# A change to a kernel

A Trainium2 kernel in raw Bass. Each change is traced through the code before it is run; then its result is given, and at the end why.

## The inputs

The reference program's inputs, by name, type and shape:

~~~text
x: float32 [8, 128, 512]
ctx_4096: float32 [8, 128, 512]
mask_BxSxS2_bk0: bool [8, 128, 128]
mask_BxSxS2_ff0: float32 [8, 128, 128]
L0_xattn_position_bias: float32 [32, 128, 128]
L0_xattn_ln_weight: float32 [512]
L0_xattn_w_q: float32 [4096, 512]
L0_xattn_w_k: float32 [4096, 512]
L0_xattn_w_v: float32 [4096, 512]
L0_xattn_w_out: float32 [512, 4096]
L0_ffn_W_org: float32 [512, 512]
L0_ffn_lora_down: float32 [8, 512, 64]
L0_ffn_lora_up: float32 [8, 64, 512]
L0_ffn_lora_keys: float32 [8, 128]
L0_ffn_Wq: float32 [128, 512]
L1_xattn_Wq: float32 [512, 512]
L1_xattn_Wk: float32 [512, 128]
L1_xattn_Wv: float32 [512, 128]
L1_xattn_Wo: float32 [512, 512]
L1_ffn_Wq: float32 [64, 512]
L1_ffn_Wr: float32 [48, 64]
L1_ffn_aux_keys: float32 [128, 64]
L1_ffn_aux_values: float32 [128, 512]
L1_ffn_Wvd: float32 [32, 512]
L1_ffn_Wvu: float32 [512, 32]
L1_ffn_Wu1: float32 [128, 512]
L1_ffn_bu1: float32 [128]
L1_ffn_Wu2: float32 [1, 128]
L1_ffn_bu2: float32 [1]
L1_ffn_gate_w1: float32 []
L1_ffn_gate_bias: float32 []
L1_ffn_log_rel: float32 [128]
L2_xattn_conv_w: float32 [1, 2, 7]
L2_xattn_bn_gamma: float32 [1]
L2_xattn_bn_beta: float32 [1]
L2_ffn_W_base: float32 [512, 512]
L2_ffn_b_base: float32 [512]
L2_ffn_W_router: float32 [8, 512]
L2_ffn_lora_A: float32 [8, 16, 512]
L2_ffn_lora_B: float32 [8, 512, 16]
L3_xattn_wq: float32 [512, 4096]
L3_xattn_wk: float32 [512, 1024]
L3_xattn_wv: float32 [512, 1024]
L3_xattn_wo: float32 [4096, 512]
L3_ffn_route_w: float32 [8, 512]
L3_ffn_A: float32 [8, 16, 512]
L3_ffn_Bw: float32 [8, 512, 16]
~~~

## The kernel

This version passes the check below. Parts that the changes do not touch are left out, as marked.

~~~python
import numpy as np
import concourse.bass as bass
from concourse import mybir
from contextlib import ExitStack
F32 = mybir.dt.float32
F32R = mybir.dt.float32r
U8 = mybir.dt.uint8
ALU = mybir.AluOpType
ACT = mybir.ActivationFunctionType
AX = mybir.AxisListType
P = 128
B = 8
D = 512
# ... lines 14 to 43 left out
        self.bank = [ctx.enter_context(nc.psum_tensor(f"bank{n}", [P, 512], F32)) for n in range(8)]
# ... lines 45 to 78 left out
def norm_stage(core, xn, xt, loads, act_first=None, pool_then=None, act_then=None, dve_then=None):
# ... lines 80 to 151 left out
def l0_attention(core, dram):
    nc, x, bank = core.nc, core.x, core.bank
    with ExitStack() as ctx:
# ... lines 155 to 207 left out
        def ring_at(t, what):
            first = isinstance(t, int) and t == 0
            return PER * t + OFFSET[what] + (8 if first and what == "qk1" else 0)
# ... lines 211 to 220 left out
        with nc.Block() as block:
# ... lines 222 to 344 left out
            def _(pe):
                def project(at, bk, w, n_w, src, n):
                    wait(pe, ring_drained, at - 3)
                    part = slice(n * HALF, (n + 1) * HALF)
                    for c in range(DC):
                        mm = product(pe, bank[bk][:, :], [w[s][:, n_w, c, :] for s in range(2)],
                                     [src[s][:, c, part] for s in range(2)], c == 0, c == DC - 1)
                    mm.then_inc(ring_full, 1)
                def value_bank(at, bk, m):
                    wait(pe, ring_drained, at - 3)
                    for b in (2 * m, 2 * m + 1):
                        for c in range(DC):
                            mm = product(pe, bank[bk][:, (b % 2) * 2 * P:(b % 2 + 1) * 2 * P],
# ... lines 358 to 371 left out
                def scores(h, needed):
                    pe.wait_ge(ring_drained, needed)
# ... lines 374 to 404 left out
                def step(t, j, at, project_next, weigh_last):
                    h = 4 * t + j
                    v = v_a if j in (1, 2) else v_b
                    w = w_qk[(j + 1) % 2]
                    scores(h, own_qk(t, j) + 4)
                    if weigh_last:
                        transpose_probs(h - 1, (j + 1) % 2)
                    if project_next:
                        project(at, 0, w, 0, qin, 0)
                    if weigh_last:
                        weigh_values(h - 1, v, (j + 1) % 2)
                    if project_next:
                        project(at + 1, 1, w, 0, qin, 1)
                        project(at + 2, 2, w, 1, cin, 0)
                        project(at + 3, 3, w, 1, cin, 1)
# ... lines 420 to 444 left out
                def turn(t, first, last):
                    pe.wait_ge(qk_ready[1], 2 * t + 1)
                    step(t, 0, ring_at(t, "qk1"), True, not first)
# ... lines 448 to 450 left out
                    step(t, 1, ring_at(t, "qk2"), True, True)
                    project_v(2 * t + 1, ring_at(t, "v_b"))
                    pe.wait_ge(qk_ready[1], 2 * t + 2)
                    step(t, 2, ring_at(t, "qk3"), True, True)
# ... lines 455 to 457 left out
                    step(t, 3, ring_at(t, "qk0"), not last, True)
# ... lines 459 to 543 left out
            def _(dve):
# ... lines 545 to 566 left out
                def drain(at, bk, dst):
                    dve.wait_ge(ring_full, at + 1)
                    dve.tensor_copy(dst, bank[bk][:, :].rearrange("p (b n) -> p b n", b=dst.shape[1])
                                    if len(dst.shape) == 3 else bank[bk][:, :]).then_inc(ring_drained, 1)
                def drain_half(at, bk, dst, n):
                    drain(at, bk, dst[:, n * HALF:(n + 1) * HALF])
# ... lines 573 to 610 left out
                def step(t, j, at, drain_next, weigh_last):
                    h = 4 * t + j
                    add_bias(h, j % 2)
                    if weigh_last:
                        copy_probs(h - 1)
                    if drain_next:
                        drain_half(at, 0, q, 0)
                    if weigh_last:
                        heads_low(h - 1, (j + 1) % 2)
                    if drain_next:
                        drain_half(at + 1, 1, q, 1)
                    normalise(h, j % 2)
                    if drain_next:
                        drain_half(at + 2, 2, k, 0)
                        drain_half(at + 3, 3, k, 1)
# ... lines 626 to 684 left out
                def turn(t, first, last):
                    step(t, 0, ring_at(t, "qk1"), True, not first)
                    add_and_rank(ring_at(t, "out_b"), 2 * t, not first)
                    step(t, 1, ring_at(t, "qk2"), True, True)
                    values_and_rank(ring_at(t, "v_b"), v_b, 2 * t, True)
                    step(t, 2, ring_at(t, "qk3"), True, True)
# ... lines 691 to 693 left out
                    step(t, 3, ring_at(t, "qk0"), not last, True)
# ... lines 695 to 703 left out
def l0_ffn(core, dram):
    nc, x, bank = core.nc, core.x, core.bank
    E, R, EC = 8, 64, 4
    with ExitStack() as ctx:
# ... lines 708 to 711 left out
        w_q, keys = pair("w_q", [P, DC, P]), sb("keys", [P, E])
# ... lines 713 to 724 left out
        pieces = [("L0f_wq", w_q, 0, DC, P)]
# ... lines 726 to 757 left out
        with nc.Block() as block:
# ... lines 759 to 771 left out
            def _(pe):
# ... lines 773 to 780 left out
                for half in range(2):
                    for c in range(DC):
                        mm = product(pe, bank[half][:, :], [w_q[s][:, c, :] for s in range(2)],
# ... lines 784 to 869 left out
def l1_attention(core, dram):
    nc, x, bank = core.nc, core.x, core.bank
    KV, G, HD = L1_GROUPS, L1_QUERIES, L1_DIM
# ... lines 873 to 876 left out
    with ExitStack() as ctx:
# ... lines 878 to 881 left out
        w_q, w_o = pair("w_q", [P, DC, D]), pair("w_o", [P, G, D])
# ... lines 883 to 894 left out
        a, at = sb("a", [P, G, KV, HD]), pair("at", [P, G, P])
# ... lines 896 to 912 left out
        with nc.Block() as block:
# ... lines 914 to 920 left out
            def _(pool):
# ... lines 922 to 932 left out
                for n, w in enumerate((w_q, w_o)):
# ... lines 934 to 957 left out
            def _(pe):
# ... lines 959 to 983 left out
                for half in range(2):
                    pe.wait_ge(core.xt_copied, B * n_norm + (half + 1) * BH)
                    for g in range(G):
                        for c in range(DC):
                            mm = product(pe, q_bank(half, g)[:, :], [w_q[s][:, c, g * P:(g + 1) * P] for s in range(2)],
# ... lines 989 to 1059 left out
            def _(act):
                act.wait_ge(raw_loaded, 16)
                act.activation(w_q[0][:, :, :], raw[:, :, :], ACT.Copy).then_inc(w_hi, 1)
# ... lines 1063 to 1097 left out
            def _(dve):
# ... lines 1099 to 1141 left out
                def divide(b, g):
                    bk = bank[6][:, 0:KV * (HD + 1)].rearrange("p (n d) -> p n d", d=HD + 1)
                    dve.wait_ge(a_full, G * b + g + 1)
                    dve.reciprocal(inv[:, :], bk[:, :, HD]).then_inc(inv_done, 1)
                    dve.wait_ge(inv_done, G * b + g + 1)
                    dve.tensor_tensor(a[:, g, :, :], bk[:, :, 0:HD], wide(inv).to_broadcast([P, KV, HD]), ALU.mult
# ... lines 1148 to 1184 left out
def l1_ffn(core, dram):
    nc, x, bank = core.nc, core.x, core.bank
    BOT, RD, SLOTS, TOPK, VB = 64, 48, P, 8, 32
# ... lines 1188 to 1190 left out
    with ExitStack() as ctx:
# ... lines 1192 to 1194 left out
        w_q, w_r, keys = sb("w_q", [P, DC, BOT]), sb("w_r", [BOT, RD]), sb("keys", [BOT, SLOTS])
# ... lines 1196 to 1208 left out
        names = (("L1f_wq", w_q), ("L1f_wr", w_r), ("L1f_keys", keys), ("L1f_values", values), ("L1f_wvd", w_vd),
# ... lines 1210 to 1227 left out
        with nc.Block() as block:
# ... lines 1229 to 1234 left out
            def _(pe):
                pe.wait_ge(loaded, 16 * len(names))
                for half in range(2):
                    part = slice(half * HALF, (half + 1) * HALF)
                    for c in range(DC):
                        mm = product(pe, bank[half][0:BOT, :], [w_q[:, c, :]], [xt[:, c, part]], c == 0, c == DC - 1)
# ... lines 1241 to 1398 left out
def l2_attention(core, dram):
    nc, x, bank = core.nc, core.x, core.bank
# ... lines 1401 to 1404 left out
    with ExitStack() as ctx:
# ... lines 1406 to 1421 left out
        step = sem("step")
# ... lines 1423 to 1431 left out
        with nc.Block() as block:
# ... lines 1433 to 1498 left out
            def _(dve):
                steps = [0]
                def mark(instruction):
                    steps[0] += 1
                    instruction.then_inc(step, 1)
                def settle():
                    dve.wait_ge(step, steps[0])
# ... lines 1506 to 1574 left out
def routed_ffn(core, dram, name, top_k, softmax, base, scaling, out=None):
    nc, x, bank = core.nc, core.x, core.bank
    E, R = 8, 16
    with ExitStack() as ctx:
# ... lines 1579 to 1583 left out
        before = sb("before", [P, 1, E, E])
# ... lines 1585 to 1587 left out
        if out is None:
# ... lines 1589 to 1591 left out
        def loads(sp):
# ... lines 1593 to 1597 left out
            if out is None:
                sp.dma_start(ctx_raw[:, :, :], dram["ctx_t"]).then_inc(ctx_loaded, 16)
        norm_stage(core, xn, xt, loads)
        a_full, a_read, step, exp_in, exp_out = sem("a_full"), sem("a_read"), sem("step"), sem("exp_in"), sem("exp_out")
# ... lines 1602 to 1605 left out
        with nc.Block() as block:
            if out is not None:
# ... lines 1608 to 1615 left out
            def _(pool):
# ... lines 1617 to 1624 left out
                if out is None:
# ... lines 1626 to 1663 left out
            def _(act):
                if out is None:
# ... lines 1666 to 1675 left out
            def _(dve):
                steps = [0]
                def then(instruction):
                    steps[0] += 1
                    instruction.then_inc(step, 1)
                    dve.wait_ge(step, steps[0])
# ... lines 1682 to 1695 left out
                dve.tensor_tensor(wide[:, :, :, :], other, own, ALU.is_gt).then_inc(step, 1)
                dve.tensor_tensor(wide2[:, :, :, :], other, own, ALU.is_equal).then_inc(step, 1)
                steps[0] += 2
                dve.wait_ge(step, steps[0])
# ... lines 1700 to 1719 left out
                for b in range(B):
                    dve.wait_ge(o_full, b + 1)
                    dve.tensor_tensor(x[:, b, :], x[:, b, :], bank[4 + b % 4][:, :], ALU.add).then_inc(o_read, 1)
                    if out is None:
# ... lines 1724 to 1729 left out
def l3_attention(core, dram):
    nc, x, bank = core.nc, core.x, core.bank
    GROUPS, G = 8, 4
    HP = P // 2
    SCALE = 1.0 / float(np.sqrt(P))
    with ExitStack() as ctx:
# ... lines 1736 to 1741 left out
        w_q = [pair("w_q0", [P, 2, DC, P]), pair("w_q1", [P, 2, DC, P])]
# ... lines 1743 to 1749 left out
        def first_high(act):
            act.wait_ge(q_loaded, 32)
            act.activation(w_q[0][0][:, :, :, :], raw_q[:, :, :, :], ACT.Copy).then_inc(q_hi, 1)
            act.wait_ge(kv_loaded, 16)
            act.activation(w_kv[0][:, :, :, :], raw_kv[:, :, :, :], ACT.Copy).then_inc(kv_hi, 1)
        def first_low(pool):
            pool.wait_ge(q_hi, 1)
            pool.tensor_tensor(w_q[0][1][:, :, :, :], raw_q[:, :, :, :], as_f32(w_q[0][0][:, :, :, :]), ALU.subtract
# ... lines 1758 to 1764 left out
        q = [sb("q0", [P, T]), sb("q1", [P, T])]
# ... lines 1766 to 1782 left out
        v_full, v_act, v_dve = sem("v_full"), sem("v_act"), sem("v_dve")
# ... lines 1784 to 1786 left out
        OFFSET = {"q1": 0, "v": 2, "out23a": 4, "q2": 8, "out23b": 10, "q3": 14, "out01a": 16, "q0": 20, "k": 22,
                  "out01b": 24}
        MISSING = {"q1": 8, "v": 8, "q2": 4}
        def ring_at(g, what):
            first = isinstance(g, int) and g == 0
            return 4 + PER * g - 8 + OFFSET[what] + (MISSING.get(what, 0) if first else 0)
        OUT_LAST = ring_at(N - 1, "q0")
        def rope_at(g, what):
            return 4 + 10 * g + {"q1": 0, "q2": 2, "q3": 4, "q0": 6, "k": 8}[what]
# ... lines 1796 to 1800 left out
        with nc.Block() as block:
# ... lines 1802 to 1824 left out
            def _(pool):
# ... lines 1826 to 1837 left out
                    rotate(0, ring, dst, free)
                    rotate(1, ring, dst, free)
                rotate_both(0, q[0], 0)
                rotate_both(2, k, 0)
                split_low(1, raw_q, w_q[1], q_hi, q_ready)
                def turn(g, first, last):
                    h = G * g
                    rotate_both(ring_at(g, "q1"), q[1], 2 * h)
                    if not last:
                        split_low(g + 1, raw_kv, w_kv, kv_hi, kv_ready)
                    rotate_both(ring_at(g, "q2"), q[0], 2 * h + 2)
                    split_low(2 * g, raw_o, w_o, o_hi, o_ready)
                    if not last:
                        split_low(2 * g + 2, raw_q, w_q[0], q_hi, q_ready)
                    rotate_both(ring_at(g, "q3"), q[1], 2 * h + 4)
                    if not last:
                        rotate_both(ring_at(g, "q0"), q[0], 2 * h + 6)
                        rotate_both(ring_at(g, "k"), k, 2 * h + 8)
                    split_low(2 * g + 1, raw_o, w_o, o_hi, o_ready)
                    if not last:
                        split_low(2 * g + 3, raw_q, w_q[1], q_hi, q_ready)
                turns(turn, pool)
            @block.tensor
            def _(pe):
                def project(n, at, bk, w, n_w, src):
                    wait(pe, ring_drained, at + n - 3)
                    part = slice(n * HALF, (n + 1) * HALF)
                    for c in range(DC):
                        mm = product(pe, bank[bk + n][:, :], [w[s][:, n_w, c, :] for s in range(2)],
                                     [src[s][:, c, part] for s in range(2)], c == 0, c == DC - 1)
                    mm.then_inc(ring_full, 1)
                def project_both(at, bk, w, n_w, src):
                    project(0, at, bk, w, n_w, src)
                    project(1, at, bk, w, n_w, src)
                def transpose_values(g):
                    pe.wait_ge(ring_drained, ring_at(g, "v") + 2)
                    wait(pe, h_drained, 2 * G * g)
                    for half in range(2):
                        for y in range(BH):
                            b = half * BH + y
                            mm = pe.transpose(bank[6 + half][:, y * P:(y + 1) * P], vt[:, b * P:(b + 1) * P],
                                              core.ident[:, :])
                        mm.then_inc(v_full, 1)
                def scores(h, j, needed):
                    pe.wait_ge(rotated, needed)
                    wait(pe, scores_read, 2 * h)
                    for half in range(2):
                        for y in range(BH):
                            t = slice((half * BH + y) * P, (half * BH + y + 1) * P)
                            mm = product(pe, bank[4 + half][:, y * P:(y + 1) * P], [q[j % 2][:, t]], [k[:, t]], True,
                                         True)
                        mm.then_inc(scores_full, 1)
                def transpose_probs(h, j):
                    pe.wait_ge(probs_ready, h + 1)
                    wait(pe, h_drained, 2 * h)
                    for half in range(2):
                        for y in range(BH):
                            mm = pe.transpose(bank[6 + half][:, y * P:(y + 1) * P], probs[j % 2][:, half * BH + y, :],
                                              core.ident[:, :])
                        mm.then_inc(t_full, 1)
                def weigh_values(h):
                    for half in range(2):
                        pe.wait_ge((t_act, t_dve)[half], h + 1)
                        for y in range(BH):
                            b = half * BH + y
                            mm = product(pe, bank[6 + half][:, y * P:(y + 1) * P], [v[:, b, :]], [probs_t[:, b, :]],
                                         True, True)
                        mm.then_inc(h_full, 1)
                def project_out(u, s, at, batches, first_bank):
                    pe.wait_ge(o_ready, u + 1)
                    pe.wait_ge(h_drained, 4 * u + 4)
                    for n, b in enumerate(batches):
                        wait(pe, ring_drained, at + n - 3)
                        for j in range(2):
                            mm = product(pe, bank[(first_bank + n) % 4][:, :],
                                         [heads[s][t][:, j, b * P:(b + 1) * P] for t in range(2)],
                                         [w_o[t][:, j, :] for t in range(2)], j == 0, j == 1)
                        mm.then_inc(ring_full, 1)
                pe.wait_ge(q_ready, 1)
                project_both(0, 0, w_q[0], 0, qin)
# ... lines 1918 to 1929 stand in the diff
                        project(1, at, bk, w, n_w, qin)
                def turn(g, first, last):
                    step(G * g, 0, rope_at(g, "q1"), ring_at(g, "q1"), 0, w_q[0], 1, True, not first)
                    for n in range(2):
                        project(n, ring_at(g, "v"), 2, w_kv, 1, cin)
                    if not first:
# ... lines 1936 to 1944 stand in the diff
                    project_out(2 * g, 0, ring_at(g, "out01a"), range(BH), 0)
                    if not last:
                        pe.wait_ge(q_ready, 2 * g + 3)
                    step(G * g + 3, 3, rope_at(g, "q3") + 2, ring_at(g, "q0"), 0, w_q[0], 0, not last, True)
                    if not last:
                        pe.wait_ge(kv_ready, g + 2)
                        project_both(ring_at(g, "k"), 2, w_kv, 0, cin)
                    project_out(2 * g, 0, ring_at(g, "out01b") - (4 if last else 0), range(BH, B), 0)
                turns(turn, pe)
                transpose_probs(G * N - 1, 3)
                weigh_values(G * N - 1)
                project_out(2 * N - 1, 1, OUT_LAST + 4, range(B), 0)
            @block.scalar
            def _(act):
                def exps(h, j):
                    act.wait_ge(top_ready, h + 1)
                    wait(act, inv_done, h)
                    for b in range(B):
                        act.activation(probs[j % 2][:, b, :], probs[j % 2][:, b, :], ACT.Exp, bias=top[:, b:b + 1],
                                       accum_out=row_sum[:, b:b + 1]).then_inc(exp_done, 1)
                def split_high(n, raw, w, loaded, per, hi, free):
                    act.wait_ge(loaded, per * (n + 1))
                    wait(act, ring_full, free)
                    sl = tuple(slice(None) for _ in raw.shape)
                    act.activation(w[0][sl], raw[sl], ACT.Copy).then_inc(hi, 1)
                def copy_probs(h):
                    act.wait_ge(t_full, 2 * h + 1)
                    act.activation(probs_t[:, 0:BH, :], bank[6][:, :].rearrange("p (b n) -> p b n", b=BH), ACT.Copy
                                   ).then_inc(t_act, 1)
                def heads_high(h, j):
                    for half in range(2):
                        act.wait_ge(h_full, 2 * h + half + 1)
                        act.activation(heads[j // 2][0][:, j % 2, half * HALF:(half + 1) * HALF], bank[6 + half][:, :],
                                       ACT.Copy).then_inc(h_hi, 1)
                split_high(1, raw_q, w_q[1], q_loaded, 32, q_hi, 0)
                def turn(g, first, last):
                    h = G * g
                    if not first:
                        copy_probs(h - 1)
                    exps(h, 0)
                    if not first:
                        wait(act, ring_full, ring_at(g - 1, "out01b") + 4)
                        heads_high(h - 1, 3)
                    if not last:
                        split_high(g + 1, raw_kv, w_kv, kv_loaded, 16, kv_hi, ring_at(g, "v") + 2)
                        split_high(2 * g + 2, raw_q, w_q[0], q_loaded, 32, q_hi, ring_at(g, "q1") + 2)
                    act.wait_ge(v_full, 2 * g + 1)
                    act.activation(v[:, 0:BH, :], bank[6][:, :].rearrange("p (b n) -> p b n", b=BH), ACT.Copy
                                   ).then_inc(v_act, 1)
                    copy_probs(h)
                    exps(h + 1, 1)
                    heads_high(h, 0)
                    split_high(2 * g, raw_o, w_o, o_loaded, 16, o_hi, 0 if first else ring_at(g, "out23b") + 4)
                    copy_probs(h + 1)
                    exps(h + 2, 2)
                    heads_high(h + 1, 1)
                    copy_probs(h + 2)
                    exps(h + 3, 3)
                    heads_high(h + 2, 2)
                    if not last:
                        split_high(2 * g + 3, raw_q, w_q[1], q_loaded, 32, q_hi, ring_at(g, "q3") + 2)
                    split_high(2 * g + 1, raw_o, w_o, o_loaded, 16, o_hi,
                               ring_at(g, "out01b") + 4 - (4 if last else 0))
                turns(turn, act)
                copy_probs(G * N - 1)
                heads_high(G * N - 1, 3)
            @block.vector
            def _(dve):
                def mask_scores(h, j):
                    wait(dve, t_full, 2 * (h - 1))
                    for half in range(2):
                        part = slice(half * BH, (half + 1) * BH)
                        dve.wait_ge(scores_full, 2 * h + half + 1)
                        dve.scalar_tensor_tensor(probs[j % 2][:, part, :],
                                                 bank[4 + half][:, :].rearrange("p (b n) -> p b n", b=BH), SCALE,
                                                 mask[:, part, :], ALU.mult, ALU.add).then_inc(scores_read, 1)
                    dve.wait_ge(scores_read, 2 * h + 2)
                    wait(dve, exp_done, B * h)
                    dve.tensor_reduce(top[:, :], probs[j % 2][:, :, :], AX.X, ALU.max).then_inc(top_raw, 1)
                    dve.wait_ge(top_raw, h + 1)
# ... lines 2025 to 2032 left out
                def rotate(n, ring, at, bk):
                    table = lambda part, n: rope[part, n:n + 1, :].to_broadcast([part.stop - part.start, BH, P])
                    low, high, whole = slice(0, HP), slice(HP, P), slice(0, P)
                    src = bank[bk + n][:, :].rearrange("p (b t) -> p b t", b=BH)
# ... lines 2037 to 2068 left out
                def step(h, j, ring, at, bk, rotate_next, weigh_last):
                    mask_scores(h, j)
                    if weigh_last:
                        copy_probs(h - 1)
                    if rotate_next:
                        rotate(0, ring, at, bk)
                    if weigh_last:
                        heads_low(h - 1, (j + 3) % 4)
                    if rotate_next:
                        rotate(1, ring, at, bk)
                    normalise(h, j)
                def turn(g, first, last):
                    step(G * g, 0, ring_at(g, "q1"), rope_at(g, "q1"), 0, True, not first)
# ... lines 2082 to 2087 left out
                    dve.tensor_copy(v[:, BH:B, :], bank[7][:, :].rearrange("p (b n) -> p b n", b=BH)
                                    ).then_inc(v_dve, 1)
                    step(G * g + 1, 1, ring_at(g, "q2"), rope_at(g, "q2"), 0, True, True)
                    if not first:
                        add_out(ring_at(g, "out23b"), range(BH, B), 2)
                    step(G * g + 2, 2, ring_at(g, "q3"), rope_at(g, "q3"), 2, True, True)
                    add_out(ring_at(g, "out01a"), range(BH), 0)
                    step(G * g + 3, 3, ring_at(g, "q0"), rope_at(g, "q0"), 0, not last, True)
                    if not last:
                        for n in range(2):
                            rotate(n, ring_at(g, "k"), rope_at(g, "k"), 2)
# ... lines 2099 to 2106 left out
        core = Core(nc, ctx)
# ... lines 2108 to 2181 left out
~~~

## The check

Each version is built for the chip and then run in the instruction-level simulator with its race detector on. The run must end, and the outputs must be finite and agree with the reference within bounds. A version can fail by a data race, a semaphore race, a deadlock, NaN or inf, wrong values, a read of memory that it has not written, or a refusal by the build. The simulator fills memory that was never written with NaN and refuses most reads of bytes that still belong to an earlier tile. The race detector takes semaphore waits and drains, with what follows from them, as order. Queue order serves between TensorE's matmuls and transposes, except in the row-tile case below; on another engine it does not order a compute instruction's write after an earlier compute instruction's read, whatever the distance. It also counts as data races, when nothing orders them, two engines on one PSUM bank and 32-partition quadrant, reads included; two matmuls from different row tiles of one tiling mode into one bank and quadrant; and two Pool instructions in which different Q7 cores both read or both write the same 16 partitions, the cores being counted from each operand's start partition. A wait on an engine's compute instruction covers its earlier compute instructions. Most reads of SBUF or PSUM bytes last written under another tensor's name are refused, padding included.

## Change 1, to the kernel above

~~~diff
--- before.py
+++ after.py
@@ -1918,12 +1918,15 @@
                 pe.wait_ge(kv_ready, 1)
                 pe.wait_ge(core.ctx2_split, DC)
                 project_both(2, 2, w_kv, 0, cin)
-                def step(h, j, needed, at, bk, w, n_w, project_next, weigh_last):
+                def step(h, j, needed, at, bk, w, n_w, project_next, weigh_last, new_values=None):
                     scores(h, j, needed)
                     if weigh_last:
                         transpose_probs(h - 1, j + 3)
                     if project_next:
                         project(0, at, bk, w, n_w, qin)
+                    if new_values is not None:
+                        pe.wait_ge(v_act, new_values + 1)
+                        pe.wait_ge(v_dve, new_values + 1)
                     if weigh_last:
                         weigh_values(h - 1)
                     if project_next:
@@ -1936,9 +1939,7 @@
                         project_out(2 * g - 1, 1, ring_at(g, "out23a"), range(BH), 0)
                     transpose_values(g)
                     pe.wait_ge(q_ready, 2 * g + 2)
-                    pe.wait_ge(v_act, g + 1)
-                    pe.wait_ge(v_dve, g + 1)
-                    step(G * g + 1, 1, rope_at(g, "q1") + 2, ring_at(g, "q2"), 0, w_q[1], 0, True, True)
+                    step(G * g + 1, 1, rope_at(g, "q1") + 2, ring_at(g, "q2"), 0, w_q[1], 0, True, True, g)
                     if not first:
                         project_out(2 * g - 1, 1, ring_at(g, "out23b"), range(BH, B), 2)
                     step(G * g + 2, 2, rope_at(g, "q2") + 2, ring_at(g, "q3"), 2, w_q[1], 1, True, True)
~~~

### Trace

1. Hunk 1 gives PE's `step` a parameter `new_values=None`. When it is set, `v_act` and `v_dve` are awaited after `project(0, ...)` and before `weigh_values(h - 1)`. Hunk 2 removes both waits between `transpose_values(g)` and the second `step` of `turn`, and passes `g` to that step. Banks 4 to 7, the ring banks, `v`, `probs_t` and the counters `v_act`, `v_dve`, `probs_ready`, `h_drained` are in reach. No shape or increment changes.

2. Does `weigh_values` still see a finished `v`? It reads `v[:, b, :]` for all eight batches. ACT writes batches 0 to BH-1 with `.then_inc(v_act, 1)`, and DVE writes the rest with `.then_inc(v_dve, 1)`. In turn g both waits ask for g+1, directly before `weigh_values(4g)`. At g=0 that is 1 and 1, at g=1 it is 2 and 2, and at g=N-1 it is N and N. The other steps come later on PE, whose waits have already passed. The read of `v` is closed by `pe.wait_ge(v_dve, new_values + 1)` and its twin.

3. The removed waits also guarded the source of those copies. `transpose_values(g)` writes `bank[6 + half][:, y * P:(y + 1) * P]`, all of banks 6 and 7. ACT reads `bank[6][:, :]` into `v`, and DVE reads `bank[7][:, :]`. What PE now issues before the moved waits is `scores(4g+1)`, `transpose_probs(4g)` and `project(0)`.

4. `scores(4g+1)` writes banks 4 and 5, not 6 or 7. Its waits are `rotated >= rope_at(g,"q1") + 2` and `scores_read >= 2(4g+1)`. At g=0 these are 6 and 2. The value 2 on `scores_read` comes from `mask_scores(0)`, early in DVE's step 0. The value 6 on `rotated` belongs to the q1 rotation, which DVE does in that same step and Pool in `rotate_both(ring_at(g, "q1"), q[1], 2 * h)`. Neither has to follow a copy into `v`.

5. `transpose_probs(4g, 3+1)` writes `bank[6 + half]` with j=4, thus `probs[0]`, the right buffer. It waits for `probs_ready >= 4g+1` and `h_drained >= 8g`. The second was already awaited by `wait(pe, h_drained, 2 * G * g)` in `transpose_values`, so it adds nothing. At g=0 it is zero; at g=1 it is 8 in both places.

6. Could `probs_ready >= 4g+1` imply the copies? The body of `normalise` and the line that increments `probs_ready` are left out. DVE's `step` calls `normalise(h, j)` last, and only after `step(G * g, 0, ...)` come lines 2082 to 2087 and then `dve.tensor_copy(v[:, BH:B, :], bank[7]...)`. Pool's printed turn only rotates and splits. ACT cannot supply the order either: `exps(h, 0)` produces the exponentials of head 4g, and the copy of bank 6 stands after it. Head 4g's probabilities can be ready before both value copies.

7. g=0 by hand: `ring_at(0,"v")` = 4-8+2+8 = 6, so `transpose_values(0)` needs `ring_drained >= 8`, raises `v_full` to 2, and PE goes on. ACT is released at `v_full >= 1` and starts reading bank 6. PE runs `scores(1)`, then passes `probs_ready >= 1` and `h_drained >= 0`, and transposes into banks 6 and 7. Nothing waits for `v_act >= 1` or `v_dve >= 1`. In a middle turn, g=1, the thresholds are 5 and 8; in the last turn they have the same form. The pair is unordered in every turn.

8. Would another PE wait close it? `q_ready >= 2g+2` comes from Pool's split of `w_q[1]`, at g=0 fed by `split_high(1, ...)` ahead of ACT's turns. `ring_drained` in `project(0)` is awaited after the transposes. So no. The Trainium skill's PSUM page says that TensorE writing a bank and quadrant which ScalarE or VectorE accesses at the same time is a collision that the hardware does not arbitrate. Here it is the same bytes as well.

9. Deadlock: the value copies need `v_full`, already issued by PE before the moved waits. At g=0, `project(0)` at ring 8 needs `ring_drained >= 5`, while 8 was already awaited. No cycle appears. Semaphore targets are unchanged, and no new ambiguous wait appears.

10. Weighing: the moved waits still protect `v`, but the sources in banks 6 and 7 lose their guard before `transpose_probs(4g)`. That is certain as a missing order from g=0 on. Wrong contents of `v` could follow on some timings, but the detector should meet the unordered PSUM write against the ACT or DVE read first. The forecast is a data race.

Verdict before the run: it fails with a data race (chance of passing: 3 in 100).

### Result

The version failed with a data race.

~~~text
PsumBankConflict: PSUM bank conflict (core 0): PE WRITE(bank6) and the earlier Activation READ(bank6) both use PSUM bank 6, partitions 0-31, and nothing orders them: the earlier instruction is Activation instruction #724 and engine PE is only synchronized with Activation instructions through #721.
Prior Instruction I-9496 : ACT Activation wait:S[l3x_v_full]>=1 out=[dt.float32@l3x_v_set:[[1024, 128], [1, 512]]] in=[dt.float32@bank6_set:[[512, 128], [1, 512]], 0, 1, 0] func=ActivationFunctionType.Copy  update:S[l3x_v_act]++1
Current Instruction I-8267 :  PE Matmult wait:S[l3x_probs_ready]>=1 out=[dt.float32@bank6_set:[[512, 128], [1, 128]]] in=[dt.float32@ident_set:[[128, 128], [1, 128]], dt.float32@l3x_probs0_set:[[1024, 128], [1, 128]]] start_tensor_calc=True stop_tensor_calc=True is_transpose=True tile_size=(128, 128) tile_position=(0, 0) 
~~~

## Trying a fix

Step 7 found this fault. Current I-8267, waiting for `probs_ready` >= 1, is the first transpose into bank6 at g=0; prior I-9496, Activation #724, is the `v_act` copy, and PE is synchronized only through #721. The `v_act` and `v_dve` waits must stand before `transpose_probs`.

~~~diff
--- before.py
+++ after.py
@@ -1921,11 +1921,11 @@
                 def step(h, j, needed, at, bk, w, n_w, project_next, weigh_last, new_values=None):
                     scores(h, j, needed)
+                    if new_values is not None:
+                        pe.wait_ge(v_act, new_values + 1)
+                        pe.wait_ge(v_dve, new_values + 1)
                     if weigh_last:
                         transpose_probs(h - 1, j + 3)
                     if project_next:
                         project(0, at, bk, w, n_w, qin)
-                    if new_values is not None:
-                        pe.wait_ge(v_act, new_values + 1)
-                        pe.wait_ge(v_dve, new_values + 1)
                     if weigh_last:
                         weigh_values(h - 1)
~~~

Both value copies now finish before `transpose_probs(4g)` overwrites banks 6 and 7, and `weigh_values` still follows the waits. Only `scores(4g+1)` moves ahead of them; it writes banks 4 and 5 under its own `rotated` and `scores_read` waits. The copies need only the earlier `v_full` and, on DVE, work that needs nothing from these scores, so no cycle appears. Left-out lines 2082 to 2087 are the small remaining risk. Chance of passing: 95 in 100.

The patched version passed the check.

The run confirms that both waits, ahead of `transpose_probs`, restore the order; the patched version was not run on a chip. It cures the fault. It gives up overlapping those transposes and `project(0, ...)` with the copies, but `scores` still precedes the waits. By the printed code, `v_dve` could be awaited just before the bank 7 half, so "must stand before `transpose_probs`" is too strict for it; that was not run. "The copies need only the earlier `v_full`" is too short for ACT: its copy also stands behind `exps(h, 0)` and, except in the last turn, two `split_high` calls, whose printed waits need nothing directly from `scores(4g+1)`. "the first transpose into bank6 at g=0" is false: `transpose_values(0)` transposes there earlier; the instruction belongs to `transpose_probs(0)`.

## Why change 1 failed

The deciding rule is that PE and ACT, or PE and DVE, on one PSUM bank and quadrant need an order. The check states it, and the Trainium skill's PSUM page calls an actual overlap a collision that the hardware does not arbitrate. Before the change, the two waits after `transpose_values(g)` held back the next transposes into banks 6 and 7 until both copies had read them. A chip can be harmed: a collision error, or `v` filled with transposed probabilities.

The trace in hindsight. The forecast was right. Steps 3, 5 and 7 decided it: the moved waits guarded the sources in banks 6 and 7 as well as `v`. Step 2 is loose where it says that the other steps come later on PE: `step(G * g, 0, ...)` comes earlier in the same turn and weighs with the previous `v`. Step 6 rested on the printed call order, since the body of `normalise` is left out; the message settles that doubt for ACT. It leaves the DVE pair on bank 7 unreported; that this pair lacks an order is read from the printed call order, not from the message.

To carry over. When a wait for a copy is moved towards the use of its destination, check also the next write to its source: here the wait on `v_act` had to precede the next PE write to bank 6, and the wait on `v_dve` the next one to bank 7.
